# A change to a kernel

A Trainium2 kernel in raw Bass. Each change is traced through the code before it is run; then its result is given, and at the end why.

## The inputs

From the reference program:

~~~python
kernel_name = 'mk_flamingo_gated_d2_seqx_r8_b63ef2'
~~~

The reference program's inputs, by name, type and shape:

~~~text
x: float32 [8, 256, 256]
ctx_2048: float32 [8, 64, 256]
g_xattn: float32 [2]
g_ffn: float32 [2]
L0_xattn_Wq: float32 [256, 256]
L0_xattn_Wg: float32 [256, 256]
L0_xattn_bg: float32 [256]
L0_xattn_Wkv: float32 [512, 256]
L0_xattn_Wo: float32 [256, 256]
L0_ffn_router_w: float32 [8, 256]
L0_ffn_w_gate: float32 [8, 256, 176]
L0_ffn_w_up: float32 [8, 256, 176]
L0_ffn_w_down: float32 [8, 176, 256]
L0_ffn_sw_gate: float32 [256, 704]
L0_ffn_sw_up: float32 [256, 704]
L0_ffn_sw_down: float32 [704, 256]
L0_ffn_shared_gate_w: float32 [256]
L1_xattn_Wq: float32 [256, 256]
L1_xattn_bq: float32 [256]
L1_xattn_Wkv: float32 [256, 512]
L1_xattn_bkv: float32 [512]
L1_xattn_Wp: float32 [256, 256]
L1_xattn_bp: float32 [256]
L1_ffn_router_w: float32 [16, 256]
L1_ffn_gate_w: float32 [16, 176, 256]
L1_ffn_up_w: float32 [16, 176, 256]
L1_ffn_down_w: float32 [16, 256, 176]
L1_ffn_shared_gate_w: float32 [704, 256]
L1_ffn_shared_up_w: float32 [704, 256]
L1_ffn_shared_down_w: float32 [256, 704]
L1_ffn_se_gate_w: float32 [1, 256]
~~~

## The kernel

This version passes the check below. Parts that the changes do not touch are left out, as marked.

~~~python
from contextlib import ExitStack
import concourse.bass as bass
from concourse import mybir
F32 = mybir.dt.float32
F16 = mybir.dt.float16
I32 = mybir.dt.int32
U32 = mybir.dt.uint32
ACT = mybir.ActivationFunctionType
ALU = mybir.AluOpType
AX = mybir.AxisListType.X
P = 128
D = 256
C = D // P
HEADS, HD = 16, 16
MAGIC = 1.5 * 2.0 ** 23
SW = 256.0
# ... lines 17 to 19 left out
HL = ((0, 0), (0, 1), (1, 0))
class Count:
    def __init__(self, sem, start):
        self.sem, self.start = sem, start
def gated_flamingo(nc, a, out):
    T = a["x"].shape[0]
    NT = T // P
# ... lines 27 to 32 left out
    EG = 2 * EI
    EC = EI // 2
    SI = a["sdn0"].shape[0]
    SG = 2 * SI
    SCH = SG // P
    SFULL = SI // P
    SREM = SI - SFULL * P
    E = (a["gu0"].shape[0], a["gu1"].shape[0])
    TOPK = (2, 4)
    NG = tuple(((T * TOPK[l] + E[l] * (P - 1)) // P + 1) // 2 for l in range(2))
    NS = tuple(2 * n for n in NG)
# ... lines 44 to 51 stand in the diff
        def sem(name):
            return ctx.enter_context(nc.semaphore(name))
        PS = ctx.enter_context(nc.psum_tensor("PS", [P, 8, 512], F32))
        x_sb = sb("x_sb", [P, NT, D])
        idf = sb("idf", [P, P])
        idh = sb("idh", [P, P], F16)
        ones_h = sb("ones_h", [P, P], F16)
        tri = sb("tri", [P, P], F16)
        headmask = sb("headmask", [P, P])
        lower = sb("lower", [P, 16, 16])
        io = sb("io", [P, P], F16)
        rid = sb("rid", [P, NT])
# ... lines 64 to 70 stand in the diff
        ctxT = sb("ctxT_hl", [P, 2, C, CTX], F16)
        EXP_COLS = 16 * (2 * C * EG + 2 * 2 * D)
        region = sb("region", [P, EXP_COLS], F16)
# ... lines 74 to 79 left out
        sgu = sb("sgu", [P, 2, C, SG], F16)
        sdn = sb("sdn", [P, 2, SFULL + 1, D], F16)
        stg = sb("stg", [P, 4, 2 * EG])
        xnT = sb("xnT", [P, 2, C, T], F16)
        KV = xnT[:, :, :, :].rearrange("p h c t -> p h (c t)").rearrange(
            "p h (b m k e) -> p h b m k e", b=NB, m=C, k=2)
# ... lines 86 to 91 stand in the diff
        BQ, BK, BP = range(3)
        bv = sb("bv", [P, C])
        nmr = sb("nmr", [P, NT])
# ... lines 95 to 102 left out
        wk1 = sb("wk1", [P, 4, 512])
        wkh = sb("wkh", [P, 8, 512], F16)
        w0_as_f32 = wa0[:, :, :, :].rearrange("p h c n -> p (h c n)").bitcast(F32)
# ... lines 106 to 111 left out
        order = sb("order", [P, 16])
        selm = sb("selm", [P, NT + 1, 16], F16)
        slotv = sb("slotv", [P, NT, 16])
        sm = sb("sm", [P, 16, 16])
        slotk = sb("slotk", [P, 4, NT])
# ... lines 117 to 122 stand in the diff
        texp = sb("texp", [1, max(NS)], I32)
        texpf = sb("texpf", [P, max(NS)])
        phase = sem("phase")
        const_ready = sem("const_ready")
# ... lines 127 to 136 left out
        zeroed = [sem(f"zeroed{l}") for l in range(2)]
# ... lines 138 to 150 left out
        def at_least(eng, s, base, n):
            if isinstance(base, int) and base + n <= 0:
                return
            assert isinstance(base, int) or n > 0, "a wait on a register's value has to be positive"
            if isinstance(s, Count):
                s, n = s.sem, n + s.start
            if isinstance(base, int):
                if base + n > 0:
                    eng.wait_ge(s, base + n)
            else:
                eng.wait_ge(s, base + n)
# ... lines 162 to 170 left out
        def bc(ap, n):
            return ap.unsqueeze(len(ap.shape)).broadcast_to(list(ap.shape) + [n])
# ... lines 173 to 191 left out
        def stats_end(n):
            nc.vector.drain()
            nc.vector.tensor_scalar(ve[:, :], mv[:, :, 1], LN_EPS, None, ALU.add).then_inc(stats_ready, 1)
        def mm3(out_, lhs, rhs, more=False, begun=False):
            for c in range(C):
                for n, (i, j) in enumerate(HL):
                    last = nc.tensor.matmul(out_, lhs(i, c), rhs(j, c), start=(c == 0 and n == 0 and not begun),
                                            stop=(c == C - 1 and n == 2 and not more))
            return last
        def bias_row(out_, row):
            for h in range(2):
                last = nc.tensor.matmul(out_, ones_h[0:1, :], row[0:1, h, :], start=False, stop=(h == 1))
            return last
# ... lines 205 to 210 stand in the diff
        r_xn = both("r_xn", NT // 2)
        r_xT = both("r_xT", NT // 2)
        r_xh = both("r_xh", NT // 2)
# ... lines 214 to 219 left out
        r_exp = both("r_exp", 1)
        r_sel = both("r_sel", 1)
        r_wd = both("r_wd", 1)
# ... lines 223 to 231 stand in the diff
        s_gu = both("s_gu", NSH)
        s_silu = both("s_silu", NSH)
        s_h = both("s_h", NSH)
        s_hh = both("s_hh", NSH)
        s_hl = both("s_hl", NSH)
        s_d = both("s_d", NSH)
        s_accr = both("s_accr", BLK)
# ... lines 239 to 241 left out
        e_gu = both("e_gu", NG[0])
        e_silu = both("e_silu", NG[0])
        e_h = both("e_h", NG[0])
        e_hT = both("e_hT", NG[0])
        e_hh = both("e_hh", NG[0])
        e_hl = both("e_hl", NG[0])
# ... lines 248 to 257 stand in the diff
        onehot_r = xnf_flat.bitcast(F16).rearrange("p (k t r) -> p k t r", k=4, t=NT)
        onehot_c = [w0_as_f32.bitcast(F16)[:, 0:TOPK[l] * NT * NS[l]].rearrange("p (k t j) -> p k t j", k=TOPK[l], t=NT)
# ... lines 260 to 272 stand in the diff
                if j < NT // 2:
                    at_least(pe, r_xn[l], 0, j + 1)
                    at_least(pe, r_xd[l], 0, j + 1)
# ... lines 276 to 289 left out
        def counts_pe(pe, l):
            at_least(pe, r_sel[l], 0, 1)
            cnt = PS[:, 6, 0:(NT + 1) * E[l]]
            nc.tensor.matmul(cnt, tri[:, :], selm[:, :, 0:E[l]], start=True, stop=False, skip_group_check=True)
            for t in range(NT):
                last = nc.tensor.matmul(PS[:, 6, (t + 1) * E[l]:(NT + 1) * E[l]], ones_h[:, :],
                                        selm[:, t:t + 1, 0:E[l]].broadcast_to([P, NT - t, E[l]]),
                                        start=False, stop=(t == NT - 1), skip_group_check=True)
# ... lines 298 to 307 stand in the diff
            act.wait_ge(rstd_ready, 2 + 2 * l)
            at_least(act, r_nm[l], 0, 1)
            for j in range(NT // 2 + 1):
                if j < NT // 2:
                    t = 2 * j
                    nc.scalar.activation(xnf[:, t, :], x_sb[:, t, :], ACT.Identity, bias=nmr[:, t:t + 1],
                                         scale=rstd[:, t:t + 1]).then_inc(r_xn[l].sem, 1)
                if j >= 1:
                    at_least(act, r_xT[l], 0, j)
                    nc.scalar.activation(xnT[:, 0, :, (j - 1) * TB:j * TB],
                                         PS[:, (j - 1) % 2, :].rearrange("p (c n) -> p c n", c=C), ACT.Copy).then_inc(r_xh[l].sem, 1)
        def softmax_act(act, l):
            at_least(act, r_shift[l], 0, 1)
            nc.scalar.activation(ex[:, :, 0:E[l]], ex[:, :, 0:E[l]], ACT.Exp)
            nc.scalar.activation(sm[:, 1, :], lg[:, :, E[l]], ACT.Exp, scale=-1.0).then_inc(r_exp[l].sem, 1)
        def route_dve(dve, l):
# ... lines 324 to 327 left out
            def normalise(t):
                nc.vector.tensor_scalar(xnf[:, t, :], x_sb[:, t, :], mv[:, t, 0:1], rstd[:, t:t + 1],
                                        ALU.subtract, ALU.mult).then_inc(r_xd[l].sem, 1)
            normalise(1)
            for j in range(NT // 2 + 1):
                if j + 1 < NT // 2:
                    normalise(2 * j + 3)
                if j < NT // 2:
                    at_least(dve, r_xh[l], 0, j + 1)
                    nc.vector.tensor_tensor(xnT[:, 1, :, j * TB:(j + 1) * TB], PS[:, j % 2, :].rearrange("p (c n) -> p c n", c=C),
                                            xnT[:, 0, :, j * TB:(j + 1) * TB], ALU.subtract).then_inc(r_xl[l].sem, 1)
                if j >= 1:
                    at_least(dve, r_lg[l], 0, j)
                    nc.vector.tensor_scalar(lg[:, 2 * j - 2:2 * j, 0:n + 1],
                                            PS[:, 2 + (j - 1) % 2, 0:2 * (n + 1)].rearrange("p (i e) -> p i e", i=2),
                                            1 / SW, None, ALU.mult).then_inc(r_lgc[l].sem, 1)
        def choose_dve(dve, l, k):
# ... lines 345 to 352 left out
            if k == 0:
                nc.vector.tensor_tensor(ex[:, :, 0:n], src, bc(sm[:, 0, :], n), ALU.subtract).then_inc(r_shift[l].sem, 1)
# ... lines 355 to 366 left out
        def weights_dve(dve, l):
# ... lines 368 to 386 left out
            nc.vector.tensor_tensor(w, w, bc(sm[:, 2, :], n), ALU.mult).then_inc(r_wd[l].sem, 1)
        def bases_dve(dve, l):
# ... lines 389 to 412 left out
            nc.vector.tensor_copy(texp[:, 0:NS[l]], texpf[0:1, 0:NS[l]]).then_inc(r_tiles[l].sem, 1)
        def slots_dve(dve, l):
            n, M, k_ = E[l], NT * E[l], TOPK[l]
# ... lines 416 to 428 left out
            nc.vector.scalar_tensor_tensor(s_, c_, -float(P), s_, ALU.mult, ALU.add)
            dve.drain()
            nc.vector.scalar_tensor_tensor(r_, s_, -1.0, rid[:, :].unsqueeze(1).broadcast_to([P, k_, NT]),
                                           ALU.mult, ALU.add).then_inc(r_slots[l].sem, 1)
        def rows_dve(dve, l, k):
            if k == 0:
# ... lines 435 to 468 stand in the diff
                at_least(sp, r_xd[l], 0, j + 1)
                sp.dma_start(token_rows(xw[l], 2 * j, 2, slice(0, D)), xnf[:, 2 * j:2 * j + 2, :]).then_inc(stored[l].sem, 16)
            at_least(sp, r_wd[l], 0, 1)
            for i in range(2):
                t = i * NT // 2
                sp.dma_start(token_rows(xw[l], t, NT // 2, slice(D, PK[l])), ex[:, t:t + NT // 2, 0:E[l]])\
# ... lines 475 to 492 stand in the diff
                if t + CR < NT:
                    load(t + CR)
                if l == 1:
# ... lines 496 to 565 stand in the diff
            at_least(pe, r_tiles[l], 0, 1)
            at_least(pe, s_h[l], 0, NSH)
            at_least(pe, s_accr[l], 0, BLK)
            at_least(pe, r_ids[l], 0, 1)
# ... lines 570 to 581 left out
            def group(base, s):
# ... lines 583 to 600 left out
                if inside(base, s, 2, NG[l] + 2):
                    e = experts(base, s - 2)
                    at_least(pe, e_y[l], base, s - 2)
                    for n in range(2):
                        last = mm3(PS[:, 7, n * D:(n + 1) * D],
                                   lambda i, c: wkh[0:EC, 4 + 2 * u + i, (2 * n + c) * P:(2 * n + c + 1) * P],
                                   lambda h, c: DN[l][:, bass.ds(e[n], 1), h, c, :].rearrange("p o n -> p (o n)"))
                    last.then_inc(e_d[l].sem, 1)
            transposes(0, 0)
            steps(pe, NG[l] + 2, XR, XR, 3, group)
            pe.drain().then_inc(experts_used, 1)
# ... lines 612 to 628 stand in the diff
                at_least(act, e_xT[l], base, s + 1)
                nc.scalar.activation(wkh[:, 2 * (s % 2), :], PS[:, 4 + s % 2, :], ACT.Copy).then_inc(e_xh[l].sem, 1)
            def group(base, s):
                u = s % 2
                if inside(base, s, 0, NG[l] - 1):
                    high_x(base, s + 1)
                if inside(base, s, 0, NG[l]):
                    at_least(act, e_gu[l], base, s + 1)
                    at_least(act, e_h[l], base, s - 1)
                    nc.scalar.activation(wk1[:, u, 0:EG].rearrange("p (n i) -> p n i", n=2), PS[:, 2 * u:2 * u + 2, 0:EI],
                                         ACT.Silu, scale=1 / SW).then_inc(e_silu[l].sem, 1)
                if inside(base, s, 1, NG[l] + 1):
                    at_least(act, e_hT[l], base, s)
                    nc.scalar.activation(wkh[0:EC, 6 - 2 * u, :], PS[0:EC, 6, :], ACT.Copy).then_inc(e_hh[l].sem, 1)
# ... lines 643 to 647 left out
        def ffn_dve(dve, l):
            n_ = E[l]
            def shared_out(b):
                at_least(dve, s_d[l], 0, (b + 1) * KSH)
                dve.drain()
                for i in range(4):
                    t = 4 * b + i
                    last = nc.vector.scalar_tensor_tensor(x_sb[:, t, :], PS[:, 4 + i // 2, i % 2 * D:(i % 2 + 1) * D],
                                                          sgate[:, t:t + 1], x_sb[:, t, :], ALU.mult, ALU.add)
# ... lines 657 to 685 stand in the diff
                nc.vector.tensor_tensor(wkh[:, 2 * (s % 2) + 1, :], PS[:, 4 + s % 2, :], wkh[:, 2 * (s % 2), :],
                                        ALU.subtract).then_inc(e_xl[l].sem, 1)
                j = slice(2 * (base + s), 2 * (base + s) + 2) if isinstance(base, int) else bass.ds(base * 2 + 2 * s, 2)
                v, r = s % 2, 2 * (s % XR)
                nc.vector.tensor_tensor(wtmp[v][:, :, 0:n_], xg[l][:, r:r + 2, D:D + n_], expert_of[l][:, j, :], ALU.mult)
# ... lines 691 to 693 left out
            def group(base, s):
# ... lines 695 to 704 left out
                if inside(base, s, 1, NG[l] + 1):
                    at_least(dve, e_hh[l], base, s)
                    nc.vector.tensor_tensor(wkh[0:EC, 7 - 2 * u, :], PS[0:EC, 6, :], wkh[0:EC, 6 - 2 * u, :],
# ... lines 708 to 715 stand in the diff
            steps(dve, NG[l] + 2, XR, XR, 3, group)
            for t in range(NT):
# ... lines 718 to 774 left out
        def values_act(act):
            act.wait_ge(p_sv, 1)
            for c in range(C):
                last = nc.scalar.activation(wa1[:, 0, c, 3 * D:4 * D], w1v[:, c, 3 * D:4 * D], ACT.Copy,
# ... lines 779 to 784 stand in the diff
                                            ACT.Copy)
        def values_dve(dve):
            dve.wait_ge(p_v, 1)
            vf = [xnf[:, 8 + 2 * m:10 + 2 * m, :].rearrange("p r d -> p (r d)") for m in range(C)]
# ... lines 789 to 795 left out
            nc.vector.tensor_scalar(svw[:, :], sv[:, :], SW * 128.0, None, ALU.mult).then_inc(p_sv, 1)
# ... lines 797 to 823 left out
        def keys_act(act):
            for t in range(KT):
                act.wait_ge(p_kT, t + 1)
                nc.scalar.activation(kT[:, :, t * P:(t + 1) * P],
                                     PS[:, 4 + t % 2, :].bitcast(F16).rearrange("p (g n) -> p g n", n=P),
                                     ACT.Copy).then_inc(p_kd, 1)
        def keys_dve(dve, j):
# ... lines 831 to 856 left out
            nc.vector.tensor_tensor(kk[:, :, :, 2, :], ki, kk[:, :, :, 0, :], ALU.subtract).then_inc(p_kq, 1)
# ... lines 858 to 948 left out
        def attn1_act(act):
            def queries(t):
                at_least(act, q_xT, 0, t + 1)
                at_least(act, q_ps, 0, t)
                nc.scalar.activation(q_hl[:, 0, :], PS[:, 7, 0:D], ACT.Copy).then_inc(q_xh, 1)
# ... lines 954 to 992 left out
        def attn1_dve(dve):
            def queries_low(t):
                at_least(dve, q_xh, 0, t + 1)
                at_least(dve, q_ps, 0, t)
                nc.vector.tensor_tensor(q_hl[:, 1, :], PS[:, 7, 0:D], q_hl[:, 0, :], ALU.subtract).then_inc(q_xl, 1)
# ... lines 998 to 1012 left out
            def maxima(s):
# ... lines 1014 to 1016 left out
                nc.vector.tensor_reduce(h_nb[u], PS[:, 2 * u:2 * u + 2, :], AX, ALU.max, negate=True).then_inc(h_max, 1)
            def copies(s):
                at_least(dve, h_pT, 0, s + 1)
                at_least(dve, h_pv, 0, s - 1)
                nc.vector.tensor_scalar(h_T[s % 2], PS[:, 4 + s % 2, :].bitcast(F16), -RB, None, ALU.add).then_inc(h_pc_dve, 1)
# ... lines 1022 to 1029 left out
            def output_low(t):
                at_least(dve, o_hi, 0, t + 1)
                at_least(dve, o_y, 0, t)
                nc.vector.scalar_tensor_tensor(o_hl[:, 1, :], PS[:, 7, 0:D], FRAC, o_hl[:, 0, :],
                                               ALU.mult, ALU.subtract).then_inc(o_lo, 1)
            def update(t):
                at_least(dve, o_y, 0, t + 1)
                nc.vector.scalar_tensor_tensor(x_sb[:, t, :], PS[:, 7, 0:D], tgw[:, 1:2], x_sb[:, t, :],
                                               ALU.mult, ALU.add).then_inc(o_x, 1)
# ... lines 1039 to 1076 left out
        GU_EARLY = half // (4 * EG)
# ... lines 1078 to 1091 left out
        def staged(n):
            rows, src = items[n][:2]
            _, c_, w_ = src.shape
# ... lines 1095 to 1106 left out
        def split_part(pl, n, part):
            rows, src, hi, lo = items[n]
# ... lines 1109 to 1118 left out
            else:
                pl.drain()
                nc.gpsimd.tensor_tensor(lo, w, hi, ALU.subtract).then_inc(stg_split[n % 4], 1)
# ... lines 1122 to 1125 left out
        def split_items(pl, first, end):
            for n in range(first, end):
                if n < GU_EARLY:
                    load_item(pl, n + 3)
                for part in range(3):
                    split_part(pl, n, part)
        @block.sync
        def _(sp):
# ... lines 1134 to 1137 left out
            sp.dma_start(x_sb[:, :, :], a["x"].rearrange("(t p) d -> p t d", p=P)).then_inc(ld_x, 16)
            sp.dma_start(g4[:, 0:2], a["g_xattn"].rearrange("(o n) -> o n", o=1).broadcast_to([P, 2])).then_inc(ld_small, 16)
            sp.dma_start(g4[:, 2:4], a["g_ffn"].rearrange("(o n) -> o n", o=1).broadcast_to([P, 2])).then_inc(ld_small, 16)
            for n, name in enumerate(("bq", "bk", "bp")):
                sp.dma_start(brow32[:, n, :], a[name].rearrange("(o n) -> o n", o=1)).then_inc(ld_small, 16)
            sp.dma_start(bv[:, :], a["bvT"]).then_inc(ld_small, 16)
            sp.dma_start(bg[:, :], a["bg"].rearrange("(o n) -> o n", o=1)).then_inc(ld_small, 16)
            sp.dma_start(w1f.rearrange("p (c n) -> p c n", c=C),
                         a["wa1"].rearrange("(c p) n -> p c n", c=C)).then_inc(ld_w1, 16)
# ... lines 1147 to 1152 stand in the diff
                    .then_inc(stg_loaded[slot], 16)
            g = a["sgu0"].rearrange("(c p) n -> p c n", c=C)
            for n in range(4):
                load(n, (0, 0), g[:, n // 2:n // 2 + 1, (n % 2) * (SG // 2):(n % 2 + 1) * (SG // 2)], SG // 2)
            d = a["sdn0"][0:SFULL * P, :].rearrange("(c p) n -> p c n", p=P)
# ... lines 1158 to 1161 left out
            def two_experts(base, s):
                for k in range(2):
                    e = base * 2 + 2 * s + k if isinstance(base, int) else bass.ds(base * 2 + (2 * s + k), 1)
                    ge = a["gu0"][e] if isinstance(base, int) else a["gu0"][e, :, :].rearrange("o h n -> (o h) n")
                    de = a["dn0"][e] if isinstance(base, int) else a["dn0"][e, :, :].rearrange("o h n -> (o h) n")
# ... lines 1167 to 1177 stand in the diff
            combine_dma(sp, 1)
            sp.wait_ge(out_done, 16 * NT)
        def split_on_pool(pl, slot, seen, cols, hi, lo, rows=P):
            pl.wait_ge(stg_loaded[slot], seen)
            w = stg[0:rows, slot, 0:cols]
# ... lines 1183 to 1186 left out
            return nc.gpsimd.tensor_tensor(lo, w, hi, ALU.subtract).then_inc(stg_split[slot], 1)
# ... lines 1188 to 1207 left out
        BEFORE_LISTS = 8
        BEFORE_KEYS = GU_EARLY + 2
        def attn1_pool(pl):
            def queries(t):
                at_least(pl, q_xT, 0, t)
                nc.gpsimd.tensor_scalar(q_row, x_sb[:, t, :], rstd[:, t:t + 1], nmr[:, t:t + 1],
                                        ALU.mult, ALU.add).then_inc(q_xn, 1)
            def query_integers(t):
# ... lines 1216 to 1227 left out
                nc.gpsimd.tensor_tensor(q_i[:, :, 1, :], q3, q_i[:, :, 0, :], ALU.subtract).then_inc(q_int, 1)
            def integers(s):
                at_least(pl, h_exp, 0, 2 * (s + 1))
                nc.gpsimd.tensor_scalar(h_e[s % NE], h_e[s % NE], 255.0, MAGIC + RB_BITS, ALU.mult, ALU.add).then_inc(h_int, 1)
# ... lines 1232 to 1248 left out
        def _(pl):
            nc.gpsimd.memset(zero[:, :], 0.0).then_inc(const_ready, 1)
            nc.gpsimd.memset(swb[:, :], SW)
            nc.gpsimd.memset(mhalf[:, :], -0.5)
            nc.gpsimd.memset(idf[:, :], 0.0)
            nc.gpsimd.memset(ones_h[:, :], 1.0)
            nc.gpsimd.memset(headmask[:, :], 1.0)
            nc.gpsimd.memset(lower[:, :, :], 1.0)
            nc.gpsimd.memset(selm[:, :, :], 0.0)
            whole = xnf[:, NT - 1, :].bitcast(I32)
            nc.gpsimd.iota(whole[:, 0:P], pattern=[[1, P]], base=0, channel_multiplier=0)
            for i in range(2):
                nc.gpsimd.iota(whole[:, P + i * NT // 2:P + (i + 1) * NT // 2], pattern=[[P, NT // 2]], base=i * (T // 2 + P) - T // 2,
                               channel_multiplier=1)
            nc.gpsimd.iota(whole[:, P + NT:P + NT + 1], pattern=[[0, 1]], base=T // 2, channel_multiplier=1)
            pl.drain()
            nc.gpsimd.affine_select(out=idf[:, :], in_=idf[:, :], compare_op=ALU.not_equal, fill=1.0, base=0,
                                    pattern=[[-1, P]], channel_multiplier=1)
            nc.gpsimd.affine_select(out=tri[:, :], in_=ones_h[:, :], compare_op=ALU.is_gt, fill=0.0, base=0,
                                    pattern=[[1, P]], channel_multiplier=-1)
            hm = headmask[:, :].rearrange("p (b d) -> p b d", d=HD)
            nc.gpsimd.affine_select(out=hm, in_=hm, compare_op=ALU.is_ge, fill=0.0, base=0,
                                    pattern=[[-HD, P // HD], [0, HD]], channel_multiplier=1)
            nc.gpsimd.affine_select(out=lower[:, :, :], in_=lower[:, :, :], compare_op=ALU.is_gt, fill=0.0, base=0,
                                    pattern=[[1, 16], [-1, 16]], channel_multiplier=0)
            nc.gpsimd.tensor_copy(io[:, :], whole[:, 0:P])
            nc.gpsimd.tensor_copy(rid[:, :], whole[:, P:P + NT])
            nc.gpsimd.tensor_copy(pio[:, :], whole[:, P + NT:P + NT + 1])
            for e in range(16):
                nc.gpsimd.memset(order[:, e:e + 1], float(16 - e))
            pl.drain()
            nc.gpsimd.affine_select(out=hm, in_=hm, compare_op=ALU.is_ge, fill=0.0, base=HD - 1,
                                    pattern=[[HD, P // HD], [0, HD]], channel_multiplier=-1)
            nc.gpsimd.tensor_copy(idh[:, :], idf[:, :])
            pl.drain().then_inc(const_ready, 1)
# ... lines 1284 to 1296 left out
        def _(act):
            act.wait_ge(ld_ctx, 16)
            nc.scalar.activation(ctxT[:, 0].rearrange("p c n -> p (c n)"), ctxf, ACT.Copy).then_inc(hi_done, 1)
            act.wait_ge(ld_w0, 16)
            nc.scalar.activation(wa0[:, 0].rearrange("p c n -> p (c n)"), w0f, ACT.Copy, scale=SW).then_inc(hi_done, 1)
            act.wait_ge(ld_w1, 16)
            nc.scalar.activation(wa1[:, 0, :, 0:3 * D], w1v[:, :, 0:3 * D], ACT.Copy, scale=SW).then_inc(hi_done, 1)
            act.wait_ge(ld_rw, 32)
            for l in range(2):
                nc.scalar.activation(rw[l][:, 0].rearrange("p c n -> p (c n)"), rwf[l], ACT.Copy, scale=SW).then_inc(hi_done, 1)
            act.wait_ge(ld_small, 112)
            nc.scalar.activation(tg[:, :], g4[:, :], ACT.Tanh).then_inc(tg_ready, 1)
            for t in range(KT + 1):
                u = t % 2
                if t < KT:
# ... lines 1312 to 1316 left out
                    nc.scalar.activation(wkh[:, 2 * u, 0:D], PS[:, u, D:2 * D], ACT.Copy, scale=1 / SW).then_inc(kv_parts, 1)
                    act.wait_ge(kv_k, t + 1)
                    nc.scalar.activation(wkh[:, 2 * u + 1, 0:D], wk1[:, 2 * u + 1, 0:D], ACT.Copy).then_inc(kv_kh, 1)
                for b in (2 * t - 2, 2 * t - 1) if t >= 1 else ():
                    act.wait_ge(sum_f, b + 1)
                    nc.scalar.activation(KV[:, 0, b].rearrange("p m k e -> p (m k e)"), la_t[b % 2],
                                         ACT.Copy).then_inc(sum_hi, 1)
# ... lines 1324 to 1337 left out
            def high_x(base, s):
                at_least(act, a_xT, base, s + 1)
                nc.scalar.activation(la_x[s % 2][0], PS[:, 0, :], ACT.Copy).then_inc(a_xh, 1)
            def batch(base, s):
# ... lines 1342 to 1345 left out
                if inside(base, s, 2, NB + 2):
                    at_least(act, a_ogT, base, s - 1)
                    at_least(act, a_out, base, s - 2)
                    nc.scalar.activation(la_oh, PS[:, 5, :], ACT.Copy).then_inc(a_ogh, 1)
                if inside(base, s, 0, NB):
# ... lines 1351 to 1355 left out
                    nc.scalar.activation(la_t[s % 2], PS[:, 2, :], ACT.Tanh, scale=0.5 / SW).then_inc(a_act, 1)
                    at_least(act, a_phi, base, s + 1)
                    at_least(act, a_nd, base, s)
                    nc.scalar.activation(la_ph, la_phi, ACT.Copy).then_inc(a_phih, 1)
# ... lines 1360 to 1370 left out
        def _(dve):
            dve.wait_ge(hi_done, 1)
            nc.vector.tensor_tensor(ctxT[:, 1].rearrange("p c n -> p (c n)"), ctxf,
                                    ctxT[:, 0].rearrange("p c n -> p (c n)"), ALU.subtract).then_inc(lo_done, 1)
            for n, (w, f) in enumerate(((wa0, w0f), (wa1, w1f), (rw[0], rwf[0]), (rw[1], rwf[1]))):
                dve.wait_ge(hi_done, n + 2)
                m = 3 * D if n == 1 else w.shape[3]
                nc.vector.scalar_tensor_tensor(w[:, 1, :, 0:m], f.rearrange("p (c n) -> p c n", c=C)[:, :, 0:m], SW,
                                               w[:, 0, :, 0:m], ALU.mult, ALU.subtract).then_inc(lo_done, 1)
# ... lines 1380 to 1384 left out
            dve.wait_ge(const_ready, 2)
            def keys_halves(t):
                u = t % 2
                dve.wait_ge(kv_parts, t + 1)
                nc.vector.scalar_tensor_tensor(wk1[:, 2 * u + 1, 0:D], wk1[:, 2 * u, 0:D], 1.0, wk1[:, 2 * u, D:2 * D],
                                               ALU.min, ALU.add).then_inc(kv_k, 1)
# ... lines 1391 to 1393 left out
                nc.vector.tensor_tensor(wkh[:, 2 * u + 1, D:2 * D], wk1[:, 2 * u + 1, 0:D], wkh[:, 2 * u + 1, 0:D],
                                        ALU.subtract).then_inc(kv_kl, 1)
            def sums(t):
                dve.wait_ge(sum_ps, t + 1)
                for b in (2 * t, 2 * t + 1):
                    f = la_t[b % 2].rearrange("p (k e) -> p k e", e=P)
                    nc.vector.tensor_tensor(f, PS[:, 2 + 2 * (t % 2) + b % 2, :].rearrange("p (k e) -> p k e", e=P),
                                            headmask[:, :].unsqueeze(1).broadcast_to([P, 4, P]), ALU.mult).then_inc(sum_f, 1)
# ... lines 1402 to 1427 left out
            def low_x(base, s):
                at_least(dve, a_xh, base, s + 1)
                nc.vector.tensor_tensor(la_x[s % 2][1], PS[:, 0, :], la_x[s % 2][0], ALU.subtract).then_inc(a_xl, 1)
            def batch(base, s):
# ... lines 1432 to 1446 left out
                if inside(base, s, 2, NB + 2):
                    at_least(dve, a_ogh, base, s - 1)
                    nc.vector.tensor_tensor(la_ol, PS[:, 5, :], la_oh, ALU.subtract).then_inc(a_ogl, 1)
# ... lines 1450 to 1472 left out
        def _(pe):
# ... lines 1474 to 1610 left out
~~~

## The check

Each version is built for the chip and then run in the instruction-level simulator with its race detector on. The run must end, and the outputs must be finite and agree with the reference within bounds. A version can fail by a data race, a semaphore race, a deadlock, NaN or inf, wrong values, a read of memory that it has not written, or a refusal by the build. The simulator fills memory that was never written with NaN and refuses most reads of bytes that still belong to an earlier tile. The race detector takes semaphore waits and drains, with what follows from them, as order. Queue order serves between TensorE's matmuls and transposes, except in the row-tile case below; on another engine it does not order a compute instruction's write after an earlier compute instruction's read, whatever the distance. It also counts as data races, when nothing orders them, two engines on one PSUM bank and 32-partition quadrant, reads included; two matmuls from different row tiles of one tiling mode into one bank and quadrant; and two Pool instructions in which different Q7 cores both read or both write the same 16 partitions, the cores being counted from each operand's start partition. A wait on an engine's compute instruction covers its earlier compute instructions. Most reads of SBUF or PSUM bytes last written under another tensor's name are refused, padding included.

## Change 1, to the kernel above

~~~diff
--- before.py
+++ after.py
@@ -44,8 +44,7 @@
     PK = tuple(D + E[l] for l in range(2))
     HW = 16.0
     xw = [nc.dram_tensor(f"token_table_{l}", [T + P, PK[l]], F32, kind="Internal").ap() for l in range(2)]
-    acc = [[nc.dram_tensor(f"routed_sum_{l}_{n}", [T + P, D], F32, kind="Internal").ap() for n in range(2)]
-           for l in range(2)]
+    ys = [nc.dram_tensor(f"rank_table_{l}", [TOPK[l] * (T + P), D], F32, kind="Internal").ap() for l in range(2)]
     with ExitStack() as ctx:
         def sb(name, shape, dt=F32):
             return ctx.enter_context(nc.sbuf_tensor("sb_" + name, shape, dt))
@@ -64,7 +63,6 @@
         pio = sb("pio", [P, 1])
         swb = sb("swb", [P, 1])
         mhalf = sb("mhalf", [P, NT])
-        zero = sb("zero", [P, max(PK)])
         wa0 = sb("wa0", [P, 2, C, 5 * D], F16)
         wa1 = sb("wa1", [P, 2, C, 4 * D], F16)
         rw = [sb(f"rw{l}", [P, 2, C, E[l] + 1], F16) for l in range(2)]
@@ -86,6 +84,7 @@
         xnf = sb("xnf", [P, NT, D])
         kT = xnf[:, 0:8, :].rearrange("p t d -> p (t d)").bitcast(F16).rearrange("p (g k) -> p g k", k=CTX)
         Vi = sb("Vi", [P, KT, D], F16)
+        zero = Vi[:, :, :].rearrange("p t d -> p (t d)").bitcast(F32)
         sv = sb("sv", [P, C])
         svw = sb("svw", [P, C])
         brow = sb("brow", [1, 3, 2, D], F16)
@@ -117,6 +116,9 @@
         slotc = sb("slotc", [P, 4, NT])
         slotm = sb("slotm", [P, 4, NT])
         ids = sb("ids", [P, max(NS)], U32)
+        dest = sb("dest", [P, max(NS)], U32)
+        idf32 = w0_as_f32[:, 2400:2400 + max(NS)]
+        idk = slotv[:, :, :].rearrange("p t e -> p (t e)")[:, 0:3 * max(NS)].rearrange("p (k j) -> p k j", k=3)
         bst2 = sb("bst2", [P, 2, 2, 16])
         tga = sb("tga", [P, 2])
         sgate = sb("sgate", [P, NT])
@@ -205,6 +207,7 @@
         KSH = SFULL + 1
         BLK = T // 512
         NSH = BLK * KSH
+        HR = 4
         def both(name, *first):
             s = sem(name)
             return Count(s, 0), Count(s, first[0])
@@ -223,9 +226,8 @@
         r_count = both("r_count", 1)
         r_slots = both("r_slots", 1)
         r_rows = both("r_rows", TOPK[0])
-        r_cols = both("r_cols", TOPK[0])
         r_list = both("r_list", 1)
-        r_ids = both("r_ids", 1)
+        r_ids = both("r_ids", 2)
         r_tiles = both("r_tiles", 1)
         stored = both("stored", 16 * (NT // 2))
         wstored = both("wstored", 32)
@@ -248,10 +250,10 @@
         e_d = both("e_d", NG[0])
         e_y = both("e_y", NG[0])
         XR = 4
-        CR = 8
+        CR = 4
         e_ld = list(zip(*(both(f"e_ld{u}", 32 * len(range(u, NG[0], XR))) for u in range(XR))))
-        e_add = list(zip(*(both(f"e_add{n}", 16 * NG[0]) for n in range(2))))
-        c_ld = list(zip(*(both(f"c_ld{r}", 32 * len(range(r, NT, CR))) for r in range(CR))))
+        e_st = list(zip(*(both(f"e_st{u}", 32 * len(range(u, NG[0], 2))) for u in range(2))))
+        c_ld = list(zip(*(both(f"c_ld{r}", 16 * len(range(r, NT, CR))) for r in range(CR))))
         c_used = both("c_used", NT)
         xnf_flat = xnf[:, :, :].rearrange("p t d -> p (t d)")
         xg = [xnf_flat[:, 0:2 * XR * PK[l]].rearrange("p (r d) -> p r d", d=PK[l]) for l in range(2)]
@@ -260,13 +262,14 @@
                     for l in range(2)]
         yb = [w0_as_f32[:, 512 * u:512 * (u + 1)] for u in range(2)]
         expert_of = [w0_as_f32[:, 1024:1024 + NS[l] * E[l]].rearrange("p (j e) -> p j e", e=E[l]) for l in range(2)]
+        yr = [[xnf_flat[:, r * TOPK[l] * D:(r + 1) * TOPK[l] * D].rearrange("p (k d) -> p k d", d=D) for r in range(CR)]
+              for l in range(2)]
         wv = [sm[:, 12 + u, 0:2] for u in range(2)]
         wtmp = [bst2[:, u, :, :] for u in range(2)]
         def token_rows(ap, t, n, cols):
             r = t * P + (P if t >= NT // 2 else 0)
             return ap[r:r + n * P, cols].rearrange("(n p) d -> p n d", p=P)
-        def ranks(l):
-            return range(TOPK[l])
+        LIST_STEP = tuple(3 * k + 8 for k in TOPK)
         def route_pe(pe, l):
             n = E[l] + 1
             for j in range(NT // 2 + 1):
@@ -298,10 +301,9 @@
             last.then_inc(r_count[l].sem, 1)
         def list_pe(pe, l, k):
             at_least(pe, r_rows[l], 0, k + 1)
-            at_least(pe, r_cols[l], 0, k + 1)
             for t in range(NT):
-                last = nc.tensor.matmul(PS[:, 7, 0:NS[l]], onehot_r[:, k, t, :], onehot_c[l][:, k, t, :],
-                                        start=(k == 0 and t == 0), stop=(k == TOPK[l] - 1 and t == NT - 1))
+                last = nc.tensor.matmul(PS[:, 7, k * NS[l]:(k + 1) * NS[l]], onehot_r[:, k, t, :], onehot_c[l][:, k, t, :],
+                                        start=(k == 0 and t == 0), stop=(t == NT - 1), skip_group_check=True)
             if k == TOPK[l] - 1:
                 last.then_inc(r_list[l].sem, 1)
         def route_act(act, l):
@@ -435,34 +437,48 @@
                 at_least(dve, stored[l], 0, 16 * (NT // 2))
                 dve.drain()
             for t in range(NT):
-                last = nc.vector.tensor_scalar(onehot_r[:, k, t, :], io[:, :], slotk[:, k, t:t + 1], slotm[:, k, t:t + 1],
-                                               ALU.is_equal, ALU.mult)
-            last.then_inc(r_rows[l].sem, 1)
+                nc.vector.tensor_scalar(onehot_r[:, k, t, :], io[:, :], slotk[:, k, t:t + 1], slotm[:, k, t:t + 1],
+                                        ALU.is_equal, ALU.mult)
+            nc.vector.tensor_tensor(onehot_c[l][:, k], io[:, 0:NS[l]].unsqueeze(1).broadcast_to([P, NT, NS[l]]),
+                                    bc(slotc[:, k, :], NS[l]), ALU.is_equal).then_inc(r_rows[l].sem, 1)
         def list_dve(dve, l):
+            k_, n = TOPK[l], NS[l]
+            found = PS[:, 7, 0:k_ * n].rearrange("p (k j) -> p k j", k=k_)
             at_least(dve, r_list[l], 0, 1)
-            nc.vector.tensor_scalar(ids[:, 0:NS[l]], PS[:, 7, 0:NS[l]], pio[:, 0:1], None, ALU.add).then_inc(r_ids[l].sem, 1)
-            nc.vector.tensor_tensor(expert_of[l], bc(texpf[:, 0:NS[l]], E[l]),
-                                    io[:, 0:E[l]].unsqueeze(1).broadcast_to([P, NS[l], E[l]]), ALU.is_equal)
+            nc.vector.tensor_reduce(idf32[:, 0:n], found.rearrange("p k j -> p j k"), AX, ALU.add)
+            for k in range(1, k_):
+                nc.vector.tensor_scalar(idk[:, k - 1, 0:n], found[:, k], 0.0, float(k * (T + P)), ALU.not_equal, ALU.mult)
+            dve.drain()
+            nc.vector.tensor_scalar(idf32[:, 0:n], idf32[:, 0:n], pio[:, 0:1], None, ALU.add)
+            nc.vector.tensor_tensor(expert_of[l], bc(texpf[:, 0:n], E[l]),
+                                    io[:, 0:E[l]].unsqueeze(1).broadcast_to([P, n, E[l]]), ALU.is_equal)
+            dve.drain()
+            nc.vector.tensor_copy(ids[:, 0:n], idf32[:, 0:n]).then_inc(r_ids[l].sem, 1)
+            for k in range(1, k_):
+                dve.drain()
+                nc.vector.tensor_tensor(idf32[:, 0:n], idf32[:, 0:n], idk[:, k - 1, 0:n], ALU.add)
+            dve.drain()
+            nc.vector.tensor_copy(dest[:, 0:n], idf32[:, 0:n]).then_inc(r_ids[l].sem, 1)
         def route_part_dve(dve, l, s):
             k_ = TOPK[l]
             if s < k_:
                 choose_dve(dve, l, s)
             elif s == k_:
                 weights_dve(dve, l)
-            elif s == k_ + 2:
+            elif s == k_ + 3:
                 bases_dve(dve, l)
-            elif s == k_ + 3:
+            elif s == k_ + 4:
                 slots_dve(dve, l)
-            elif k_ + 4 <= s < 2 * k_ + 4:
-                rows_dve(dve, l, s - k_ - 4)
-            elif s == 2 * k_ + 7:
+            elif k_ + 6 <= s < 3 * k_ + 6 and (s - k_) % 2 == 0:
+                rows_dve(dve, l, (s - k_ - 6) // 2)
+            elif s == LIST_STEP[l]:
                 list_dve(dve, l)
         def route_part_pe(pe, l, s):
             k_ = TOPK[l]
-            if s == k_ + 1:
+            if s == k_ + 2:
                 counts_pe(pe, l)
-            elif k_ + 6 <= s < 2 * k_ + 6:
-                list_pe(pe, l, s - k_ - 6)
+            elif k_ + 8 <= s < 3 * k_ + 8 and (s - k_) % 2 == 0:
+                list_pe(pe, l, (s - k_ - 8) // 2)
         def table_dma(sp, l):
             for j in range(NT // 2):
                 at_least(sp, r_xn[l], 0, j + 1)
@@ -475,18 +491,14 @@
                     .then_inc(wstored[l].sem, 16)
         def zero_fill(sp, l):
             sp.dma_start(xw[l][T // 2:T // 2 + P, :], zero[:, 0:PK[l]]).then_inc(zeroed[l], 16)
-            for n in range(2):
-                sp.dma_start(acc[l][n].rearrange("(p r) d -> p r d", p=P),
-                             zero[:, 0:D].unsqueeze(1).broadcast_to([P, (T + P) // P, D])).then_inc(zeroed[l], 16)
         def combine_dma(sp, l):
-            for n in range(2):
-                at_least(sp, e_add[l][n], 0, 16 * NG[l])
+            for u in range(2):
+                at_least(sp, e_st[l][u], 0, 32 * (NG[l] // 2))
             def load(t):
                 r = t % CR
+                rows = t * P + (P if t >= NT // 2 else 0)
                 at_least(sp, c_used[l], 0, t + 1 - CR)
-                for n in range(2):
-                    sp.dma_start(xnf[:, 2 * r + n:2 * r + n + 1, :], token_rows(acc[l][n], t, 1, slice(0, D)))\
-                        .then_inc(c_ld[l][r].sem, 16)
+                sp.dma_start(yr[l][r], ys[l].rearrange("(k r) d -> r k d", k=TOPK[l])[rows:rows + P]).then_inc(c_ld[l][r].sem, 16)
             for t in range(CR):
                 load(t)
             for t in range(NT):
@@ -496,70 +508,59 @@
                     at_least(sp, c_used[l], 0, t + 1)
                     sp.dma_start(out.rearrange("(t p) d -> t p d", p=P)[t], x_sb[:, t, :]).then_inc(out_done, 16)
         def ffn_pool(pl, l):
-            def columns(k):
-                for t in range(NT):
-                    last = nc.gpsimd.tensor_scalar(onehot_c[l][:, k, t, :], io[:, 0:NS[l]], slotc[:, k, t:t + 1], None,
-                                                   ALU.is_equal)
-                last.then_inc(r_cols[l].sem, 1)
             def gather(g):
                 at_least(pl, e_h[l], 0, g + 1 - XR)
                 for n in range(2):
                     nc.gpsimd.indirect_dma_start(xg[l][:, 2 * (g % XR) + n, :], None, xw[l][:, :],
                                                  bass.IndirectOffsetOnAxis(ap=ids[:, 2 * g + n:2 * g + n + 1], axis=0))\
                         .then_inc(e_ld[l][g % XR].sem, 16)
-            def add(g):
+            def scatter(g):
                 at_least(pl, e_y[l], 0, g + 1)
                 for n in range(2):
-                    at_least(pl, e_add[l][n], 0, 16 * g)
-                    nc.gpsimd.indirect_dma_start(acc[l][n][:, :],
-                                                 bass.IndirectOffsetOnAxis(ap=ids[:, 2 * g + n:2 * g + n + 1], axis=0),
-                                                 yb[g % 2][:, n * D:(n + 1) * D], None, compute_op=ALU.add)\
-                        .then_inc(e_add[l][n].sem, 16)
+                    nc.gpsimd.indirect_dma_start(ys[l][:, :],
+                                                 bass.IndirectOffsetOnAxis(ap=dest[:, 2 * g + n:2 * g + n + 1], axis=0),
+                                                 yb[g % 2][:, n * D:(n + 1) * D], None).then_inc(e_st[l][g % 2].sem, 16)
             if l == 0:
                 for n in range(3):
                     load_item(pl, n)
-                split_items(pl, 0, BEFORE_LISTS)
-            at_least(pl, r_slots[l], 0, 1)
-            for k in ranks(l):
-                columns(k)
-            if l == 0:
-                split_items(pl, BEFORE_LISTS, GU_EARLY)
-            at_least(pl, r_ids[l], 0, 1)
+                split_items(pl, 0, GU_EARLY)
+            at_least(pl, r_ids[l], 0, 2)
             at_least(pl, stored[l], 0, 16 * (NT // 2))
             at_least(pl, wstored[l], 0, 32)
-            pl.wait_ge(zeroed[l], 48)
+            pl.wait_ge(zeroed[l], 16)
             for g in range(NG[l] + 6):
                 if g < NG[l]:
                     gather(g)
                 if g >= 6:
-                    add(g - 6)
+                    scatter(g - 6)
         def ffn_pe(pe, l):
-            def shared_step(s, front, back):
+            def shared_gate_up(s):
                 u, k, b = s % 2, s % KSH, s // KSH
-                if front:
-                    at_least(pe, s_h[l], 0, s - 1)
-                    for h in range(2 if k < SFULL else 1):
-                        last = mm3(PS[:, 2 * u + h, :], lambda i, c: sgu[:, i, c, (2 * k + h) * P:(2 * k + h + 1) * P],
-                                   lambda j, c: xnT[:, j, c, b * 512:(b + 1) * 512])
-                    last.then_inc(s_gu[l].sem, 1)
-                if back:
-                    kd, v = (s - 1) % KSH, (s - 1) % 2
-                    r = P if kd < SFULL else SREM
-                    at_least(pe, s_hh[l], 0, s)
-                    at_least(pe, s_hl[l], 0, s)
-                    if kd == 0:
-                        at_least(pe, s_accr[l], 0, (s - 1) // KSH)
-                    for i in range(4):
-                        for n, (h, j) in enumerate(HL):
-                            last = nc.tensor.matmul(PS[:, 4 + i // 2, i % 2 * D:(i % 2 + 1) * D],
-                                                    wkh[0:r, 2 * h + v, i * P:(i + 1) * P],
-                                                    sdn[0:r, j, kd, :], start=(kd == 0 and n == 0 and i % 2 == 0),
-                                                    stop=(kd == KSH - 1 and n == 2), skip_group_check=True)
-                    last.then_inc(s_d[l].sem, 1)
+                at_least(pe, s_h[l], 0, s - 1)
+                for h in range(2 if k < SFULL else 1):
+                    last = mm3(PS[:, 2 * u + h, :], lambda i, c: sgu[:, i, c, (2 * k + h) * P:(2 * k + h + 1) * P],
+                               lambda j, c: xnT[:, j, c, b * 512:(b + 1) * 512])
+                last.then_inc(s_gu[l].sem, 1)
+            def shared_down(s):
+                k, v = s % KSH, s % HR
+                r = P if k < SFULL else SREM
+                at_least(pe, s_hl[l], 0, s + 1)
+                if k == 0:
+                    at_least(pe, s_accr[l], 0, s // KSH)
+                for i in range(4):
+                    for n, (h, j) in enumerate(HL):
+                        last = nc.tensor.matmul(PS[:, 4 + i // 2, i % 2 * D:(i % 2 + 1) * D],
+                                                wkh[0:r, HR * h + v, i * P:(i + 1) * P],
+                                                sdn[0:r, j, k, :], start=(k == 0 and n == 0 and i % 2 == 0),
+                                                stop=(k == KSH - 1 and n == 2), skip_group_check=True)
+                last.then_inc(s_d[l].sem, 1)
             at_least(pe, r_lgc[l], 0, NT // 2)
             pe.wait_ge(shared_ready[l], 1)
-            for s in range(NSH + 1):
-                shared_step(s, s < NSH, s > 0)
+            for s in range(NSH + 2):
+                if s < NSH:
+                    shared_gate_up(s)
+                if s >= 2:
+                    shared_down(s - 2)
                 route_part_pe(pe, l, s)
             pe.drain().then_inc(shared_used, 1)
             pe.wait_ge(experts_ready[l], 1)
@@ -612,17 +613,21 @@
             if l == 0:
                 meet(pe, 3)
         def ffn_act(act, l):
-            def shared_step(s):
-                u, k = s % 2, s % KSH
-                r = P if k < SFULL else SREM
+            def shared_silu(s):
+                u, r = s % 2, (P if s % KSH < SFULL else SREM)
                 at_least(act, s_gu[l], 0, s + 1)
                 at_least(act, s_h[l], 0, s - 1)
                 nc.scalar.activation(wk1[0:r, u, :], PS[0:r, 2 * u, :], ACT.Silu, scale=1 / SW).then_inc(s_silu[l].sem, 1)
+            def shared_high(s):
+                u, r = s % 2, (P if s % KSH < SFULL else SREM)
                 at_least(act, s_h[l], 0, s + 1)
-                at_least(act, s_d[l], 0, s - 1)
-                nc.scalar.activation(wkh[0:r, u, :], wk1[0:r, 2 + u, :], ACT.Copy).then_inc(s_hh[l].sem, 1)
-            for s in range(NSH):
-                shared_step(s)
+                at_least(act, s_d[l], 0, s + 1 - HR)
+                nc.scalar.activation(wkh[0:r, s % HR, :], wk1[0:r, 2 + u, :], ACT.Copy).then_inc(s_hh[l].sem, 1)
+            for s in range(NSH + 1):
+                if s < NSH:
+                    shared_silu(s)
+                if s >= 1:
+                    shared_high(s - 1)
                 if s == 0:
                     softmax_act(act, l)
             def high_x(base, s):
@@ -657,29 +662,37 @@
                 last.then_inc(s_accr[l].sem, 1)
             def combine(t):
                 r = t % CR
-                at_least(dve, c_ld[l][r], 0, 32 * (t // CR + 1))
-                for n in range(2):
+                at_least(dve, c_ld[l][r], 0, 16 * (t // CR + 1))
+                y = yr[l][r]
+                if l == 1:
+                    nc.vector.tensor_tensor(y[:, 0:2, :], y[:, 0:2, :], y[:, 2:4, :], ALU.add)
+                for k in range(2):
                     dve.drain()
-                    last = nc.vector.scalar_tensor_tensor(x_sb[:, t, :], xnf[:, 2 * r + n, :], tga[:, l:l + 1],
+                    last = nc.vector.scalar_tensor_tensor(x_sb[:, t, :], y[:, k, :], tga[:, l:l + 1],
                                                           x_sb[:, t, :], ALU.mult, ALU.add)
                 last.then_inc(c_used[l].sem, 1)
-            def shared_step(s, front, back):
-                u, k, b = s % 2, s % KSH, s // KSH
-                if front:
-                    r = P if k < SFULL else SREM
-                    at_least(dve, s_silu[l], 0, s + 1)
-                    at_least(dve, s_hh[l], 0, s - 1)
-                    up = PS[0:r, 2 * u + 1, :] if k < SFULL else PS[SREM:2 * SREM, 2 * u, :]
-                    nc.vector.scalar_tensor_tensor(wk1[0:r, 2 + u, :], up, 1 / SW, wk1[0:r, u, :],
-                                                   ALU.mult, ALU.mult).then_inc(s_h[l].sem, 1)
-                    at_least(dve, s_hh[l], 0, s + 1)
-                    at_least(dve, s_d[l], 0, s - 1)
-                    nc.vector.tensor_tensor(wkh[0:r, 2 + u, :], wk1[0:r, 2 + u, :], wkh[0:r, u, :],
-                                            ALU.subtract).then_inc(s_hl[l].sem, 1)
-                if back and k == 0:
-                    shared_out(b - 1)
-            for s in range(NSH + 1):
-                shared_step(s, s < NSH, s > 0)
+            def shared_product(s):
+                u, k = s % 2, s % KSH
+                r = P if k < SFULL else SREM
+                dve.drain()
+                at_least(dve, s_silu[l], 0, s + 1)
+                at_least(dve, s_hh[l], 0, s - 1)
+                up = PS[0:r, 2 * u + 1, :] if k < SFULL else PS[SREM:2 * SREM, 2 * u, :]
+                nc.vector.scalar_tensor_tensor(wk1[0:r, 2 + u, :], up, 1 / SW, wk1[0:r, u, :],
+                                               ALU.mult, ALU.mult).then_inc(s_h[l].sem, 1)
+            def shared_low(s):
+                u, r = s % 2, (P if s % KSH < SFULL else SREM)
+                at_least(dve, s_hh[l], 0, s + 1)
+                at_least(dve, s_d[l], 0, s + 1 - HR)
+                nc.vector.tensor_tensor(wkh[0:r, HR + s % HR, :], wk1[0:r, 2 + u, :], wkh[0:r, s % HR, :],
+                                        ALU.subtract).then_inc(s_hl[l].sem, 1)
+            for s in range(NSH + 3):
+                if s >= KSH + 2 and (s - 2) % KSH == 0:
+                    shared_out((s - 2) // KSH - 1)
+                if s < NSH:
+                    shared_product(s)
+                if 1 <= s < NSH + 1:
+                    shared_low(s - 1)
                 route_part_dve(dve, l, s)
             def low_x(base, s):
                 at_least(dve, e_xh[l], base, s + 1)
@@ -708,8 +721,7 @@
                                             ALU.subtract).then_inc(e_hl[l].sem, 1)
                 if inside(base, s, 2, NG[l] + 2):
                     at_least(dve, e_d[l], base, s - 1)
-                    for n in range(2):
-                        at_least(dve, e_add[l][n], base * 16, 16 * (s - 3))
+                    at_least(dve, e_st[l][u], base * 16, 32 * ((s - 2) // 2))
                     nc.vector.tensor_copy(yb[u], PS[:, 7, :]).then_inc(e_y[l].sem, 1)
             dve.drain()
             low_x(0, 0)
@@ -779,6 +791,8 @@
                                             scale=svw[:, c:c + 1])
             last.then_inc(p_wh, 1)
             act.wait_ge(p_vT, 1)
+            for l in range(2):
+                act.wait_ge(zeroed[l], 16)
             for m in range(C):
                 nc.scalar.activation(Vi[:, :, m * P:(m + 1) * P],
                                             PS[:, 6 + m, :].bitcast(F16)[:, 0:CTX].rearrange("p (t n) -> p t n", n=P),
@@ -1147,6 +1161,9 @@
             for l in range(2):
                 sp.dma_start(rwf[l].rearrange("p (c n) -> p c n", c=C),
                              a[f"rw{l}"].rearrange("(c p) n -> p c n", c=C)).then_inc(ld_rw, 16)
+            sp.wait_ge(const_ready, 1)
+            for l in range(2):
+                zero_fill(sp, l)
             def load(slot, rounds, src, cols, rows=P):
                 at_least(sp, stg_split[slot], *rounds)
                 sp.dma_start(stg[0:rows, slot, 0:cols].rearrange("p (c n) -> p c n", n=src.shape[-1]), src)\
@@ -1167,11 +1184,8 @@
                     load(2 * k, (base, 2 + s), ge.rearrange("(c p) n -> p c n", c=C), 2 * EG)
                     load(2 * k + 1, (base, 2 + s), de.rearrange("(c p) n -> p c n", c=2), 2 * D, EC)
             steps(sp, E[0] // 2, 1, 0, 0, two_experts)
-            sp.wait_ge(const_ready, 1)
-            zero_fill(sp, 0)
             table_dma(sp, 0)
             combine_dma(sp, 0)
-            zero_fill(sp, 1)
             for n in range(EARLY_LOADS, len(items)):
                 load_item(sp, n)
             table_dma(sp, 1)
~~~

### Trace

1. Hunks in order.
- `acc` tables go; `ys[l]` of TOPK*(T+P) rows arrives.
- `zero` becomes an F32 view of `Vi`.
- New `dest`, `idf32` (in `wa0`), `idk` (in `slotv`).
- `HR = 4`; `r_cols` goes; `r_ids` counts 2 per layer; `CR` is 4; `e_add` becomes `e_st[u]`; `c_ld` is 16 per load; `yr` views of `xnf`.
- `list_pe` writes separate columns of bank 7 per rank; `rows_dve` also writes `onehot_c`; `list_dve` builds `ids` and `dest`.
- Route steps are spread out.
- `zero_fill` shrinks and moves early; `combine_dma` loads ranks; Pool scatters without accumulating.
- Shared-expert loops on PE, ACT and DVE are re-pipelined.
- `combine`, the `yb` wait and a `zeroed` wait before `Vi` change.

2. `zero`. Pool's first memset writes the view and raises `const_ready`; SP does `sp.wait_ge(const_ready, 1)` before both fills. ACT's overwrite of `Vi` follows `act.wait_ge(zeroed[l], 16)` for both layers, so it follows the DMA reads and, through them, the memset. Name and bytes belong to `Vi` throughout. The memset waits on nothing, so SP cannot block. Each `zeroed[l]` receives exactly 16, as Pool's wait now says.

3. Row arithmetic. `rid` is row minus T/2: negative in the first half, at least 128 in the second. A valid slot holds `rid - s` with s in 0..127, hence at most -1 or at least 1. Zero therefore marks padding, and `not_equal 0.0` times k*(T+P) is right. `pio` adds T/2+p, so padding maps to row T/2+p of rank 0. `dest` = row + k*(T+P) matches `"(k r) d -> r k d"`. Every token has every rank, so all rows that `combine_dma` reads get written. Leaving `ys` unfilled is safe.

4. `list_pe`. The sole `start` is k=0, t=0. The Trainium skill's PSUM page says that this clears the bank's bits, later columns then being overwritten on first write and added afterwards. Ranks use disjoint columns, and nothing printed opens another group in bank 7 between them. The removed `r_cols` wait is covered: `onehot_c` is now written by the DVE instruction that raises `r_rows`, after the row one-hots.

5. Sizes. The uses of `yr` and `xnf` indicate NT=16, so T=2048. With at most 16 experts NS[1] = 80: four ranks take 320 columns of 512. `idk` needs 240 of 256 elements. `idf32` covers 2400..2479 of 2560 floats, beyond `expert_of`'s end at 2304. `onehot_c` (5120 halves) does overlap it, but `list_dve` waits for `r_list`, after PE's last read. `yr[1]` ends at 4*4*256 = 4096, all of `xnf`.

6. `list_dve`. The reduce and compares read one PSUM operand each, legal on DVE. Drains stand before the in-place add, before the `ids` copy, between that copy and each add, and before the `dest` copy. PE still waits `r_ids` at 1; bank 7 was read out before that increment, so its later bank 7 use is ordered. Pool waits for 2, so `dest` is ready; layer 1's base is 2.

7. Shared pipeline. PE step s runs gate_up(s) after s_h ≥ s-1, then down(s-2) after s_hl ≥ s-1. ACT step s runs silu(s), then high(s-1) after s_h ≥ s. DVE step s runs product(s), then low(s-1) after s_hh ≥ s. At s=0 no wait concerns an older item. At s=6, high(5) waits s_d ≥ 2, so down(1) has released slot 5%4=1. Low halves use slots 4..7. The dropped `s_hh` wait on PE follows from `s_hl`, since low waited on high. Product's rewrite of `wk1[2+u]` after low(s-2)'s read is closed by its `dve.drain()`. At s=NSH no product drains, but low's `s_hh` wait implies product(NSH-1) ended.

8. Deadlock? `shared_out(b)` at s=(b+1)*KSH+2 waits s_d ≥ s-2, met by PE step s-1, which needs low(s-3) from DVE step s-2. PE's next block start at step s waits for that output. The last is s=NSH+2, inside `range(NSH + 3)`. Counts on PE at k_+2 need `r_sel`, raised at DVE k_-1; bases follow at k_+3. For l=1, rows run at 10,12,14,16, lists at 12..18 and `list_dve` at 20. This needs NSH+2 ≥ 20. With BLK=4, KSH of 5 or more suffices. The stage width SG/2 ≤ 2*EG and SREM=64 are compatible with that, and nothing printed contradicts it.

9. `yb` and `e_st`. Group g reuses parity g%2 after 32*(g//2). At a loop trip with s=4 the wait is base*16+32, positive as the assertion demands. Two DMAs share a count, but the wait is for all issued so far on that parity. The final wait 32*(NG//2) covers parity 0 only for even NG; (32+E)/2 and (64+E)/2 are even for 4, 8, 12 or 16 experts.

10. `combine`. Load t+4 waits c_used ≥ t+1. For l=1 the in-place sum of ranks is drained before use, and each `x_sb` update is drained. `c_ld` steps are 16 and layer 1 starts at 64, matching four loads per slot. Layer 1's `onehot_c` over `yb` follows layer 0's scatters through `e_st`, `c_ld` and DVE's own order.

11. Are scatters unordered against each other? Valid rows are unique across tiles. Padding slots of two tiles can both name row T/2+p, and the n=0 and n=1 DMAs have no wait between them. The DMA page states that DMAs are unordered without a semaphore. Both writes carry zeros from the zero token rows, and `combine_dma` skips rows T/2..T/2+127, so no value depends on order. Whether the detector compares indirect destinations is not settled by the printed lines; this remains a possible data race.

12. Weighing. Semaphore totals, PSUM groups, buffer lifetimes and the step schedule close. The riskiest new access is the unordered scatter into `ys`: the distinct `dest` rows close it for data that is read, and `e_st` closes the later load, while shared padding rows stay open to a detector's complaint. The forecast leans to a pass, a data race being the alternative.

Verdict before the run: it passes the check (chance of passing: 60 in 100).

### Result

The version failed with a data race.

~~~text
RaceCondition: Single-core race (core 0)
WRITE(rank_table_0) without proper synchronization with prior op WRITE(rank_table_0) that updates e_st0 to 304, but this WRITE only waited on e_st0 >= 288. Both are SDMA packets (numbered per (queue, engine) ring, over the whole run, in the order their producers registered them): prior is packet #92 on SWDGE queue 0 (qPoolDynamic) engine 2; current is packet #93 on SWDGE queue 0 (qPoolDynamic) engine 2: same ring (engine 2), but no packet from #92 up to (not including) #93 carries DMB or WB, and a bit on the later packet itself orders nothing before it. Remedy: DMB or WB on the earlier packet  [cut]
Prior Instruction I-848 :  PL DMACopy out=[dt.float32@rank_table_0_set:[[256, 4352], [1, 256]]] in=[dt.float32@sb_wa0_set:[[2560, 128], [1, 256]], dt.uint32@sb_dest_set+36:[[80, 128], [1, 1]], R[Pool_last_index_846]] queue=qPoolDynamic mode=Copy oob_is_err=True cce_op=AluOpType.bypass single_packet=False ant_dge_precooked=False  update:S[e_st0]+=16
Current Instruction I-851 :  PL DMACopy out=[dt.float32@rank_table_0_set:[[256, 4352], [1, 256]]] in=[dt.float32@sb_wa0_set+256:[[2560, 128], [1, 256]], dt.uint32@sb_dest_set+37:[[80, 128], [1, 1]], R[Pool_last_index_849]] queue=qPoolDynamic mode=Copy oob_is_err=True cce_op=AluOpType.bypass single_packet=False ant_dge_precooked=False  update:S[e_st0]+=16
~~~

## Trying a fix

Step 11 left this open. Group 18 writes through `dest` columns 36 and 37: the first DMA raises `e_st0` to 304, the second waited only for 288. Padding needs a row of its own per tile and partition, which keeps scatters unchained. The message's remedy is cut.

~~~diff
--- before.py
+++ after.py
@@ -45,5 +45,5 @@
     HW = 16.0
     xw = [nc.dram_tensor(f"token_table_{l}", [T + P, PK[l]], F32, kind="Internal").ap() for l in range(2)]
-    ys = [nc.dram_tensor(f"rank_table_{l}", [TOPK[l] * (T + P), D], F32, kind="Internal").ap() for l in range(2)]
+    ys = [nc.dram_tensor(f"rank_table_{l}", [TOPK[l] * (T + P) + NS[l] * P, D], F32, kind="Internal").ap() for l in range(2)]
     with ExitStack() as ctx:
         def sb(name, shape, dt=F32):
@@ -119,4 +119,5 @@
         dest = sb("dest", [P, max(NS)], U32)
         idf32 = w0_as_f32[:, 2400:2400 + max(NS)]
+        idp = w0_as_f32[:, 2400 + max(NS):2400 + 2 * max(NS)]
         idk = slotv[:, :, :].rearrange("p t e -> p (t e)")[:, 0:3 * max(NS)].rearrange("p (k j) -> p k j", k=3)
         bst2 = sb("bst2", [P, 2, 2, 16])
@@ -446,7 +447,10 @@
             found = PS[:, 7, 0:k_ * n].rearrange("p (k j) -> p k j", k=k_)
             at_least(dve, r_list[l], 0, 1)
+            nc.vector.tensor_scalar(idp[:, 0:n], io[:, 0:n], float(P), float(k_ * (T + P) - T // 2), ALU.mult, ALU.add)
             nc.vector.tensor_reduce(idf32[:, 0:n], found.rearrange("p k j -> p j k"), AX, ALU.add)
             for k in range(1, k_):
                 nc.vector.tensor_scalar(idk[:, k - 1, 0:n], found[:, k], 0.0, float(k * (T + P)), ALU.not_equal, ALU.mult)
+            dve.drain()
+            nc.vector.scalar_tensor_tensor(idp[:, 0:n], idf32[:, 0:n], 0.0, idp[:, 0:n], ALU.is_equal, ALU.mult)
             dve.drain()
             nc.vector.tensor_scalar(idf32[:, 0:n], idf32[:, 0:n], pio[:, 0:1], None, ALU.add)
@@ -458,4 +462,6 @@
                 dve.drain()
                 nc.vector.tensor_tensor(idf32[:, 0:n], idf32[:, 0:n], idk[:, k - 1, 0:n], ALU.add)
+            dve.drain()
+            nc.vector.tensor_tensor(idf32[:, 0:n], idf32[:, 0:n], idp[:, 0:n], ALU.add)
             dve.drain()
             nc.vector.tensor_copy(dest[:, 0:n], idf32[:, 0:n]).then_inc(r_ids[l].sem, 1)
@@ -499,5 +505,6 @@
                 rows = t * P + (P if t >= NT // 2 else 0)
                 at_least(sp, c_used[l], 0, t + 1 - CR)
-                sp.dma_start(yr[l][r], ys[l].rearrange("(k r) d -> r k d", k=TOPK[l])[rows:rows + P]).then_inc(c_ld[l][r].sem, 16)
+                ranked = ys[l][0:TOPK[l] * (T + P), :].rearrange("(k r) d -> r k d", k=TOPK[l])
+                sp.dma_start(yr[l][r], ranked[rows:rows + P]).then_inc(c_ld[l][r].sem, 16)
             for t in range(CR):
                 load(t)
~~~

Padding in tile j now goes to row `TOPK[l] * (T + P) + j * P + p`, past every row that is loaded, so no two scatters of a layer share a row. `ids` keeps its values. `idp` fills floats 2480 to 2559 of `wa0`, exactly its end, and drains separate each use. Remaining risks are the larger DRAM table and a later fault in layer 1's schedule, which the stopped run never reached; a pass is likelier. Chance of passing: 77 in 100.

The patched version passed the check.

The pass confirms that rows of their own for padding remove the reported overlap, and that no further race, deadlock or wrong value shows in this check; the patched version was not run on a chip. It cures the fault without ordering the scatters against each other. The price is NS[l] × P more DRAM rows per table, the last 80 floats of `wa0` for `idp`, and more DVE instructions and drains in `list_dve`.

## Why change 1 failed

In columns 36 and 37, padding slots of the same partition p name the same row T/2+p of `ys[0]`. For this check, two writes to one row need an order between them, even when they carry the same bytes. The Trainium skill's DMA page says that only a completion semaphore gives it: within one ring a later write is not ordered after an earlier write, and nothing is ordered across engines.

In the passing kernel, separate `acc[l][n]` tables and `at_least(pl, e_add[l][n], 0, 16 * g)` kept such writes apart. The change removed both.

A chip could land these writes in either order. By the code only the checker objects: both carry zeros, and `combine_dma` skips those rows.

The trace in hindsight. Step 11 found the place and rightly kept "a possible data race" open; its remark that "no value depends on order" is true as well. The stated check fails a data race whatever the accesses carry, so equal zeros close nothing. The error is in step 12 and the verdict: they leaned to a pass on "the distinct `dest` rows" for data that is read, which says nothing about the padding rows that step 11 had described.

Step 3 had the fact too, that padding maps to row T/2+p of rank 0, but did not ask how many tiles write that row.

The sizes of step 5 hold: NS[1] = 80 agrees with the row length of `dest` in the message, and T = 2048 with the 4352 rows of the table.

To carry over. When a change drops the waits or the separate tables that kept scatters apart, work out the destination of padding slots too: two unordered DMAs writing one row fail this check even if both write zeros and nobody reads the row.
